# A change to a kernel

A Trainium2 kernel in raw Bass. Each change is traced through the code before it is run; then its result is given, and at the end why.

## The inputs

The reference program's inputs, by name, type and shape:

~~~text
L0_attn_x: float32 [4, 256, 256]
L0_attn_w_qkv: float32 [256, 768]
L0_attn_q_scale: float32 [16]
L0_attn_k_scale: float32 [16]
L0_attn_norm1_w: float32 [256]
L0_attn_norm2_w: float32 [256]
L0_attn_gg_w1: float32 [256, 64]
L0_attn_gg_w2: float32 [64, 1]
L0_attn_w_o: float32 [256, 256]
L0_attn_mem_w1: float32 [256, 1024]
L0_attn_mem_w2: float32 [1024, 256]
L0_attn_ffn_w1: float32 [256, 682]
L0_attn_ffn_w3: float32 [256, 682]
L0_attn_ffn_w2: float32 [682, 256]
L0_ffn_W_up: float32 [256, 256]
L0_ffn_W_down: float32 [256, 256]
L0_ffn_W_gate: float32 [8, 256]
L0_ffn_W_expert: float32 [256, 256]
L1_attn_W_DKV_w: float32 [64, 256]
L1_attn_W_DKV_b: float32 [64]
L1_attn_W_UK_w: float32 [2048, 64]
L1_attn_W_UK_b: float32 [2048]
L1_attn_W_UV_w: float32 [2048, 64]
L1_attn_W_UV_b: float32 [2048]
L1_attn_W_KR_w: float32 [64, 128]
L1_attn_W_KR_b: float32 [64]
L1_attn_W_DQ_w: float32 [192, 256]
L1_attn_W_DQ_b: float32 [192]
L1_attn_W_UQ_w: float32 [2048, 192]
L1_attn_W_UQ_b: float32 [2048]
L1_attn_W_QR_w: float32 [64, 128]
L1_attn_W_QR_b: float32 [64]
L1_attn_W_O_w: float32 [256, 2048]
L1_attn_W_O_b: float32 [256]
L1_ffn_gate_w: float32 [16, 256]
L1_ffn_w1: float32 [16, 352, 256]
L1_ffn_w2: float32 [16, 256, 176]
L1_ffn_shared_w1: float32 [704, 256]
L1_ffn_shared_w2: float32 [256, 352]
~~~

## The kernel

This version passes the check below. Parts that the changes do not touch are left out, as marked.

~~~python
from contextlib import ExitStack
import numpy as np
import concourse.bass as bass
from concourse import mybir
F32 = mybir.dt.float32
R32 = mybir.dt.float32r
BF16 = mybir.dt.bfloat16
I32 = mybir.dt.int32
ALU = mybir.AluOpType
ACT = mybir.ActivationFunctionType
AX_X = mybir.AxisListType.X
T = 1024
NT = T // 128
SLOT = 832
NRAW = 3
NPART = 4
NEG = -1.0e30
SM_OFF = {}
_at = 0
for _name, _n in (("ident", 128), ("cos", 32), ("sin", 32), ("qs", 16), ("ks", 16), ("dk", 2), ("dq", 2),
                  ("mh", 8), ("nw", 4), ("ggw2", 64), ("cb", 3), ("bo", 256), ("mask0", 512), ("mask1", 384)):
    SM_OFF[_name] = (_at, _at + _n)
    _at += _n
SM_N = _at
CHUNKS = [("qkv0", 832, True), ("qkv1", 832, True)]
# ... lines 26 to 33 left out
CH_OFF = {}
# ... lines 35 to 38 left out
W_N = _at
class Engine:
    def __init__(self, sem):
        self.sem, self.count, self.todo, self.seen = sem, 0, [], {}
    def wait(self, *tokens):
        for sem, value in tokens:
            if self.seen.get(id(sem), 0) < value:
                self.seen[id(sem)] = value
                self.todo.append(lambda e, s=sem, v=value: e.wait_ge(s, v))
    def op(self, f, *tokens, signal=True):
        self.wait(*tokens)
        if signal:
            self.count += 1
            self.todo.append(lambda e: f(e).then_inc(self.sem, 1))
            return (self.sem, self.count)
        self.todo.append(f)
        return None
    def dma(self, out, in_, sem, value, *tokens):
        self.wait(*tokens)
        self.todo.append(lambda e: e.dma_start(out, in_).then_inc(sem, 16))
        return (sem, value)
    def play(self, e):
        for f in self.todo:
            f(e)
class Slot:
    def __init__(self, *parts):
        self.parts, self.free = parts, ()
class Ring:
    def __init__(self, slots):
        self.slots, self.at = slots, 0
    def take(self):
        s = self.slots[self.at % len(self.slots)]
        self.at += 1
        assert s.free is not None
        free, s.free = s.free, None
        return s, free
def build(nc, x, w, sm, sel, out):
    outer = ExitStack()
    with outer:
        def sb(name, shape, dt=F32, ctx=outer):
            return ctx.enter_context(nc.sbuf_tensor(name, shape, dt))
        def semaphore(name):
            return outer.enter_context(nc.semaphore(name))
        banks = [outer.enter_context(nc.psum_tensor(f"ps{i}", [128, 512], F32)) for i in range(8)]
        bank_free = [()] * 8
        def bank_ring(ids):
            r = Ring([Slot(banks[i]) for i in ids])
            for s, i in zip(r.slots, ids):
                s.free = bank_free[i]
            return r
        def ring_done(r, ids):
            for s, i in zip(r.slots, ids):
                bank_free[i] = s.free
        pe = Engine(semaphore("s_pe"))
        dve = Engine(semaphore("s_dve"))
        act = Engine(semaphore("s_act"))
        pool = Engine(semaphore("s_pool"))
        sp = Engine(semaphore("s_sp"))
        XO = sb("XO", [128, NT, 256])
        X1 = sb("X1", [128, NT, 256])
        NB = sb("NB", [128, NT, 256])
        AO = sb("AO", [128, NT, 256])
        AT = (sb("ATh", [128, 2, T], R32), sb("ATl", [128, 2, T], R32))
        BT = (sb("BTh", [128, 2, T], R32), sb("BTl", [128, 2, T], R32))
        SM = sb("SM", [128, SM_OFF["mask0"][0]])
        sm_ = lambda n: SM[:, SM_OFF[n][0]:SM_OFF[n][1]]
        ident = sm_("ident")
        raws = [(sb(f"wr{i}", [128, SLOT]), semaphore(f"s_w{i}")) for i in range(NRAW)]
        parts = [(sb(f"wh{i}", [128, SLOT], R32), sb(f"wl{i}", [128, SLOT], R32)) for i in range(NPART)]
        NTW = (sb("NTh", [128, 8, 256], R32), sb("NTl", [128, 8, 256], R32))
        MTW = (sb("MTh", [128, 2, 1024], R32), sb("MTl", [128, 2, 1024], R32))
        RTW = (sb("RTh", [128, 2, 16], R32), sb("RTl", [128, 2, 16], R32))
# ... lines 111 to 118 left out
        s_in = semaphore("s_in")
        s_sm = semaphore("s_sm")
        s_out = semaphore("s_out")
        xv = x.rearrange("(t p) d -> p t d", p=128)
        s_x2 = semaphore("s_x2")
# ... lines 124 to 162 left out
        def chunk(name):
            i = index[name]
            if CHUNKS[i][2]:
                hi, lo = parts[part_of[i] % NPART]
                return hi, lo, split_done[i]
            return raws[i % NRAW][0], None, loaded[i]
        def chunk_done(name, token):
            i = index[name]
            if CHUNKS[i][2]:
                part_read[part_of[i]] = token
            else:
                raw_read[i] = token
            pump()
# ... lines 176 to 178 left out
        s_mk = semaphore("s_mk")
        masks = AO[:, :, :].rearrange("p t d -> p (t d)")[:, 0:896]
        t_mk = sp.dma(masks, sm[:, n_early:], s_mk, 16)
        def mm3(o, terms, *tokens, first=True, last=True, skip=False, signal=True):
            n = len(terms)
            pe.wait(*tokens)
            t = None
            for i, ((lh, ll), (rh, rl)) in enumerate(terms):
                for c, (a, b) in enumerate(((lh, rh), (lh, rl), (ll, rh))):
                    fin = i == n - 1 and c == 2
                    t = pe.op(lambda e, a=a, b=b, s=(first and i == 0 and c == 0), p=(last and fin):
                              e.matmul(o, a, b, start=s, stop=p, skip_group_check=skip), signal=fin and signal)
            return t
        def split_from(hi, lo, src, *tokens, scale=None):
            if scale is None:
                a = act.op(lambda e: e.copy(hi, src), *tokens)
                return dve.op(lambda e: e.tensor_tensor(lo, src, hi.bitcast(F32), ALU.subtract), a)
            a = act.op(lambda e: e.activation(hi, src, ACT.Copy, scale=scale), *tokens)
            return dve.op(lambda e: e.scalar_tensor_tensor(out=lo, in0=src, scalar=scale, in1=hi.bitcast(F32),
                                                           op0=ALU.mult, op1=ALU.subtract), a)
        def turn(src, dst, ring, half, ready, free=(), scale=None):
            done = []
            for k in range(2):
                s, fr = ring.take()
                b = s.parts[0]
                for c in range(4):
                    t = pe.op(lambda e, c=c, k=k, b=b: e.transpose(b[:, c * 128:(c + 1) * 128],
                              src[:, half * 4 + c, k * 128:(k + 1) * 128], ident), ready[c], t_sm, *fr,
                              signal=c == 3)
                sl = slice(half * 512, half * 512 + 512)
                t = split_from(dst[0][:, k, sl], dst[1][:, k, sl], b[:, :], t, *free,
                               scale=None if scale is None else scale[:, k:k + 1])
                s.free = (t,)
                done.append(t)
            return done[-1]
        def tilemean(src, half, ready):
            for c in range(4):
                t = half * 4 + c
                a = dve.op(lambda e, t=t: e.bn_stats(st[:, t, :], src[:, t, :]), ready[c], signal=True)
                a = dve.op(lambda e, t=t: e.bn_aggr(mv[:, t, :], st[:, t, :]), a)
            return a
        def rsqrt_small(o, i, *tokens):
            n = i.shape[-1]
            return pool.op(lambda e: e.tensor_tensor(o, i, negh[:, 0:n], ALU.pow), t_negh, *tokens)
        def rsqrt_newton(y, v, hx, tmp, *tokens):
            dve.op(lambda e: e.tensor_scalar(hx, v, -0.5, None, ALU.mult), *tokens)
            d = dve.op(lambda e: e.tensor_scalar(y.bitcast(I32), v.bitcast(I32), -0.5, 1597463007.0, ALU.mult, ALU.add))
            for _ in range(3):
                d = dve.op(lambda e: e.tensor_tensor(tmp, y, y, ALU.mult), d)
                d = dve.op(lambda e: e.tensor_tensor(tmp, tmp, hx, ALU.mult), d)
                d = dve.op(lambda e: e.scalar_tensor_tensor(out=y, in0=tmp, scalar=1.5, in1=y, op0=ALU.add,
                                                            op1=ALU.mult), d)
            return d
        def layernorm(src, dst, half, ready, free=()):
            a = tilemean(src, half, ready)
            hs = slice(half * 4, half * 4 + 4)
            a = dve.op(lambda e: e.tensor_scalar(ve[:, hs], mv[:, hs, 1], 1e-5, None, ALU.add), a)
            p = rsqrt_small(rs[:, hs], ve[:, hs], a)
            out_ = []
            for c in range(4):
                t = half * 4 + c
                out_.append(dve.op(lambda e, t=t: e.tensor_scalar(dst[:, t, :], src[:, t, :], mv[:, t, 0:1],
                                   rs[:, t:t + 1], ALU.subtract, ALU.mult), p, *free))
            return out_
        l0 = ExitStack()
        VK = sb("VK", [128, NT, 16 * 33], ctx=l0)
        QKT = sb("QKT", [128, 4, T], ctx=l0)
        KB = [sb("KB0", [128, 8, 256], ctx=l0)]
# ... lines 247 to 260 left out
        CT = sb("CT", [128, 2, 2, 16], ctx=lq)
        ST = sb("ST", [128, 2, 2, 16], ctx=lq)
# ... lines 263 to 327 left out
        def first_norm(half):
            hs = slice(half * 4, half * 4 + 4)
            xn[half] = layernorm(XO, X1, half, [t_x[half]] * 4)
            a = dve.op(lambda e, hs=hs: e.tensor_tensor(v2[:, hs], rs[:, hs], rs[:, hs], ALU.mult))
            a = dve.op(lambda e, hs=hs: e.tensor_tensor(v2[:, hs], v2[:, hs], mv[:, hs, 1], ALU.mult), a)
            a = dve.op(lambda e, hs=hs: e.tensor_scalar(v2[:, hs], v2[:, hs], 1e-6, None, ALU.add), a)
            p = rsqrt_small(r2[:, hs], v2[:, hs], a)
            rd0[half] = [dve.op(lambda e, t=t: e.tensor_scalar(NB[:, t, :], X1[:, t, :], r2[:, t:t + 1], None, ALU.mult), p,
                                xn[half][t % 4]) for t in range(half * 4, half * 4 + 4)]
        def first_turn(half):
            t_h[half] = turn(NB, AT, ring4, half, rd0[half], scale=sm_("nw")[:, 0:2])
# ... lines 339 to 345 left out
        def project(t):
# ... lines 347 to 359 left out
            QK, QS = s1.parts[0], s2.parts[0]
# ... lines 361 to 375 left out
        def head_norms(b):
            cs = slice(b * 64, b * 64 + 64)
            d = dve.op(lambda e: e.tensor_scalar(sso[:, cs], sso[:, cs], 1.0 / 16, 1e-6, ALU.mult, ALU.add), t_sq[2 * b + 1])
            t_rope[2 * b] = t_rope[2 * b + 1] = rsqrt_newton(rq[:, cs], sso[:, cs], hx[:, :], ntmp[:, :], d)
            ag = act.op(lambda e: e.activation(gt[:, 2 * b:2 * b + 2], gz[:, 2 * b:2 * b + 2], ACT.Tanh, scale=0.5),
                        t_gz[2 * b + 1])
            held[("g", b)] = dve.op(lambda e: e.scalar_tensor_tensor(out=gq[:, 2 * b:2 * b + 2], in0=gt[:, 2 * b:2 * b + 2],
                                    scalar=1.0, in1=sm_("dk"), op0=ALU.add, op1=ALU.mult), ag)
        def rotate(t):
# ... lines 385 to 387 left out
            QK, QS, QR = s1.parts[0], s2.parts[0], s3.parts[0]
# ... lines 389 to 403 left out
        def rotated(t):
            tt = t % 2
            s1, s2, s3, dc, pq = held[t]
            QS, QR = s2.parts[0], s3.parts[0]
# ... lines 408 to 454 left out
        SS = [sb(f"SS{i}", [128, 512], ctx=l0) for i in range(2)]
        PT = [sb(f"PT{i}", [128, 512], ctx=l0) for i in range(3)]
# ... lines 457 to 461 left out
        rS, rT, rO, rM = bank_ring((0, 1, 2)), bank_ring((3, 4)), bank_ring((5, 6)), bank_ring((7,))
# ... lines 463 to 481 left out
        def make_kb(b, g):
            s, fr = kbr.take()
            for h in range(8):
                eng = dve if h % 2 else pool
                tk = eng.op(lambda e, h=h, s=s: e.tensor_scalar(
                    s.parts[0][:, h, :], QKT[:, 2 + g, b * 256:(b + 1) * 256], sm_("mh")[:, h:h + 1], 0.0,
                    ALU.mult, ALU.add), t_qkt[2 * b], t_qkt[2 * b + 1], *fr)
                if h == 6:
                    tp = tk
            kb_now[(b, g)] = (s, (tp, tk))
# ... lines 492 to 534 left out
        def weigh(u, s4, a):
# ... lines 536 to 541 left out
            for i in range(nh):
                h = h0 + i
                o = bk[:, h * 33:(h + 1) * 33]
                H = 8 * g + h
# ... lines 546 to 572 left out
        def o_project(t, ring):
            hi, lo, tw = chunk("wo")
            s, fr = ring.take()
            b = s.parts[0]
            ts_ = slice(t * 128, (t + 1) * 128)
            p = mm3(b[:, 0:256], [((BT[0][:, k, ts_], BT[1][:, k, ts_]), (hi[:, k * 256:k * 256 + 256], lo[:, k * 256:k * 256 + 256]))
                                  for k in range(2)], tw, t_at[t // 4], *fr)
            t_ow[t] = act.op(lambda e: e.copy(AO[:, t, :], b[:, 0:256]), p)
            s.free = (t_ow[t],)
            if t == NT - 1:
                chunk_done("wo", p)
        def turn_qm(half, ring):
            t_qm[half] = turn(NB, AT, ring, half, t_ao[half * 4:half * 4 + 4])
        def turn_at(half, ring):
            t_at[half] = turn(AO, BT, ring, half, t_ao[half * 4:half * 4 + 4])
        fill = {29: lambda: turn_qm(0, rM), 31: lambda: turn_at(0, rM)}
# ... lines 589 to 614 left out
        HH = [(sb(f"HHh{i}", [128, 512], R32, ctx=mlp), sb(f"HHl{i}", [128, 512], R32, ctx=mlp)) for i in range(3)]
# ... lines 616 to 621 left out
        def run_mlp(names, gated, ring, xin, ready, before=(), after=lambda half: (), combine=None, lag=2, at={}):
# ... lines 623 to 643 left out
            def step(j, half):
# ... lines 645 to 660 left out
                A, B = s1.parts[0], s2.parts[0]
# ... lines 662 to 705 left out
        def ybank(t):
            return banks[t // 2][:, (t % 2) * 256:(t % 2) * 256 + 256]
        ring4 = bank_ring((4, 5, 6, 7))
        turn_qm(1, ring4)
        def second_half():
            turn_at(1, ring4)
            for t in range(4, 8):
                o_project(t, ring4)
        t_x1, t_xo, t_x, t_x2 = [None] * NT, [None] * NT, [None] * NT, [None] * NT
        t_hf, t_hm = [None, None], [None, None]
        def after_mem(half, y):
            def one(t):
                s1, f1 = t1r.take()
                A = s1.parts[0]
                a = act.op(lambda e: e.activation(A[:, 0:256], ybank(t), ACT.Tanh, scale=0.5), y[t | 1], *f1)
                bank_free[t // 2] = (a,)
                d = dve.op(lambda e: e.scalar_tensor_tensor(out=A[:, 0:256], in0=A[:, 0:256], scalar=1.0,
                           in1=AO[:, t, :], op0=ALU.add, op1=ALU.mult), a, t_ow[t])
                d = dve.op(lambda e: e.scalar_tensor_tensor(out=X1[:, t, :], in0=A[:, 0:256], scalar=0.5,
                           in1=X1[:, t, :], op0=ALU.mult, op1=ALU.add), d)
                s1.free = (d,)
                t_x1[t] = d
            def pair(c):
                one(half * 4 + c)
                one(half * 4 + c + 1)
            def norm():
                hs = slice(half * 4, half * 4 + 4)
                a = tilemean(X1, half, t_x1[half * 4:half * 4 + 4])
                a = dve.op(lambda e: e.tensor_tensor(v2[:, hs], mv[:, hs, 0], mv[:, hs, 0], ALU.mult), a)
                a = dve.op(lambda e: e.scalar_tensor_tensor(out=v2[:, hs], in0=v2[:, hs], scalar=1e-6,
                           in1=mv[:, hs, 1], op0=ALU.add, op1=ALU.add), a)
                p = rsqrt_small(r2[:, hs], v2[:, hs], a)
                norm.rd = [dve.op(lambda e, t=t: e.tensor_scalar(NB[:, t, :], X1[:, t, :], r2[:, t:t + 1], None, ALU.mult),
                                  p, t_qm[1]) for t in range(half * 4, half * 4 + 4)]
            def turned():
                for t in range(half * 4, half * 4 + 4):
                    t_xo[t] = pool.op(lambda e, t=t: e.tensor_tensor(XO[:, t, :], XO[:, t, :], X1[:, t, :], ALU.add),
                                      t_x1[t])
                t_hf[half] = turn(NB, BT, ring4, half, norm.rd, scale=sm_("nw")[:, 2:4])
# ... lines 745 to 747 left out
        def after_ffn(half, y):
            def add():
                for t in range(half * 4, half * 4 + 4):
                    t_x[t] = dve.op(lambda e, t=t: e.tensor_tensor(XO[:, t, :], XO[:, t, :], ybank(t), ALU.add),
                                    y[t | 1], t_xo[t])
                    bank_free[t // 2] = (t_x[t],)
            def norm():
                norm.rd = layernorm(XO, NB, half, t_x[half * 4:half * 4 + 4], free=(t_hf[half],))
            def turned():
                t_hn[half] = turn(NB, AT, ring4, half, norm.rd)
            return [add, norm, turned]
        rest = run_mlp([f"ffn{j}" for j in range(6)], True, ring4, BT, t_hf, before=rest, after=after_ffn)
# ... lines 760 to 763 left out
        t_rw = [None, None]
        t_hl = [None, None]
        def up(half):
            hi, lo, tw = chunk("up")
            sl = slice(half * 512, half * 512 + 512)
            for m in range(2):
                s, fr = ring4.take()
                b = s.parts[0]
                p = mm3(b[:, :], [((hi[:, m * 256 + k * 128:m * 256 + k * 128 + 128], lo[:, m * 256 + k * 128:m * 256 + k * 128 + 128]),
                                   (AT[0][:, k, sl], AT[1][:, k, sl])) for k in range(2)], tw, t_hn[half], *fr)
                a = act.op(lambda e, b=b, m=m: e.activation(BT[0][:, m, sl], b[:, :], ACT.Relu), p)
                d = dve.op(lambda e, b=b, m=m: e.scalar_tensor_tensor(
                    out=BT[1][:, m, sl], in0=b[:, :], scalar=0.0, in1=BT[0][:, m, sl].bitcast(F32), op0=ALU.max,
                    op1=ALU.subtract), a)
                s.free = (d,)
# ... lines 779 to 781 left out
        def expert(half):
            hi, lo, tw = chunk("exp")
            for t in range(half * 4, half * 4 + 4):
                s, fr = ring4.take()
                b = s.parts[0]
                ts_ = slice(t * 128, (t + 1) * 128)
                p = mm3(b[:, 0:264], [((AT[0][:, k, ts_], AT[1][:, k, ts_]), (hi[:, k * 264:k * 264 + 264], lo[:, k * 264:k * 264 + 264]))
                                      for k in range(2)], tw, t_hn[half], *fr)
                d = dve.op(lambda e, b=b, t=t: e.max(top[:, t, :], b[:, 256:264]), p)
                lg[t] = act.op(lambda e, b=b, t=t: e.copy(AO[:, t, :], b[:, 0:256]), d)
                s.free = (lg[t],)
            if half == 1:
                chunk_done("exp", p)
            h = slice(half * 4, half * 4 + 4)
            d = dve.op(lambda e: e.tensor_tensor(e2[:, 0, h], top[:, h, 1], top[:, h, 0], ALU.subtract), d)
            a = act.op(lambda e: e.activation(e2[:, 1, h], e2[:, 0, h], ACT.Exp), d)
            d = dve.op(lambda e: e.tensor_scalar(e2[:, 2, h], e2[:, 1, h], 1.0, None, ALU.add), a)
            d = dve.op(lambda e: e.reciprocal(e2[:, 3, h], e2[:, 2, h]), d)
            d = dve.op(lambda e: e.tensor_tensor(e2[:, 2, h], e2[:, 1, h], e2[:, 3, h], ALU.mult), d)
            t_rw[half] = dve.op(lambda e: e.tensor_tensor(e2[:, 0, h], e2[:, 2, h], e2[:, 3, h], ALU.add), d)
        def ffn_down(half):
            hi, lo, tw = chunk("down")
            for t in range(half * 4, half * 4 + 4):
                s, fr = ring4.take()
                b = s.parts[0]
                ts_ = slice(t * 128, (t + 1) * 128)
                p = mm3(b[:, 0:256], [((BT[0][:, k, ts_], BT[1][:, k, ts_]), (hi[:, k * 256:k * 256 + 256], lo[:, k * 256:k * 256 + 256]))
                                      for k in range(2)], tw, t_r[half], *fr)
                d = dve.op(lambda e, t=t: e.scalar_tensor_tensor(out=XO[:, t, :], in0=AO[:, t, :], scalar=e2[:, 0, t:t + 1],
# ... lines 811 to 816 left out
        def next_norm(half):
            next_norm.rd = layernorm(XO, NB, half, t_x2[half * 4:half * 4 + 4], free=(t_hn[half],))
        up(0)
        rest[0]()
# ... lines 821 to 826 left out
        expert(1)
        rd_l = [next_norm.rd, None]
        ffn_down(1)
        t_hl[0] = turn(NB, AT, ring4, 0, rd_l[0])
        next_norm(1)
        rd_l[1] = next_norm.rd
        ring_done(ring4, (4, 5, 6, 7))
        mlp_end = (last_of(pe), last_of(act), last_of(dve), last_of(pool))
        mlp.close()
        l1 = ExitStack()
        QH = [(sb(f"QHh{i}", [128, 8, 256], R32, ctx=l1), sb(f"QHl{i}", [128, 8, 256], R32, ctx=l1)) for i in range(2)]
        UT = (sb("UTh", [128, 8, 256], R32, ctx=l1), sb("UTl", [128, 8, 256], R32, ctx=l1))
        CD = (sb("CDh", [128, T], R32, ctx=l1), sb("CDl", [128, T], R32, ctx=l1))
        x1f = X1[:, :, :].rearrange("p t d -> p (t d)")
        aof = AO[:, :, :].rearrange("p t d -> p (t d)")
        CF = x1f[:, 0:1024]
        CN = x1f[:, 1024:1536].rearrange("p (t c) -> p t c", t=NT)
        rr = sb("rr", [128, NT, 16], ctx=l1)
        rrs = sb("rrs", [128, NT, 16], ctx=l1)
        PB = [sb(f"PB{i}", [128, 2, 256], ctx=l1) for i in range(3)]
        PN = [aof[:, i * 512:i * 512 + 512] for i in range(3)]
        sml = sb("sml", [128, 6, 10], ctx=l1)
        cb = sm_("cb")
        t_c, t_cq, t_cn, t_rr = [None, None], [None, None], [None, None], [None, None]
        SC = float(1.0 / np.sqrt(128.0))
        def latent(half, m, ring):
            hi, lo, tw = chunk("proj")
            sl = slice(half * 512, half * 512 + 512)
            s, fr = ring.take()
            b = s.parts[0]
            p = mm3(b[:, :], [((hi[:, k * 384 + m * 128:k * 384 + m * 128 + 128], lo[:, k * 384 + m * 128:k * 384 + m * 128 + 128]),
                               (AT[0][:, k, sl], AT[1][:, k, sl])) for k in range(2)], tw, t_hl[half], *fr)
            ho, lo2 = (CD[0][:, sl], CD[1][:, sl]) if m == 0 else (BT[0][:, m - 1, sl], BT[1][:, m - 1, sl])
            a = act.op(lambda e: e.activation(ho, b[:, :], ACT.Identity, bias=cb[:, m:m + 1]), p, *mlp_end)
            d = dve.op(lambda e: e.scalar_tensor_tensor(
                out=lo2, in0=b[:, :], scalar=cb[:, m:m + 1], in1=ho.bitcast(F32), op0=ALU.add, op1=ALU.subtract), a)
            if m == 0:
                d = dve.op(lambda e: e.tensor_scalar(CF[:, sl], b[:, :], cb[:, 0:1], None, ALU.add))
                t_c[half] = d
            s.free = (d,)
            t_cq[half] = d
            if half == 1 and m == 2:
                chunk_done("proj", p)
        def latent_rest(half, ring):
            s, fr = ring.take()
            b = s.parts[0]
            for c in range(4):
                p = pe.op(lambda e, c=c: e.transpose(b[:, c * 64:c * 64 + 64],
                          CF[0:64, half * 512 + c * 128:half * 512 + (c + 1) * 128], ident[0:64, 0:64]), t_c[half], *fr)
            hs = slice(half * 4, half * 4 + 4)
            for c in range(4):
                t = half * 4 + c
                ts_ = slice(t * 128, (t + 1) * 128)
                p = mm3(b[:, 256 + c * 16:256 + (c + 1) * 16], [((BT[0][:, k, ts_], BT[1][:, k, ts_]),
                        (RTW[0][:, k, :], RTW[1][:, k, :])) for k in range(2)], t_cq[half], fuse.done)
            t_cn[half] = act.op(lambda e: e.copy(CN[:, hs, :], b[:, 0:256].rearrange("p (t c) -> p t c", c=64)), p)
            a = dve.op(lambda e: e.tensor_copy(rr[:, hs, :], b[:, 256:320].rearrange("p (t h) -> p t h", h=16)), t_cn[half])
            t_rr[half] = dve.op(lambda e: e.tensor_scalar(rrs[:, hs, :], rr[:, hs, :], SC, None, ALU.mult), a)
            s.free = (a,)
        rS, rT, rU, rM = bank_ring((0, 1, 2)), bank_ring((3, 4)), bank_ring((5, 6)), bank_ring((7,))
        pbr = Ring([Slot(b) for b in PB])
        pnr = Ring([Slot(b) for b in PN])
        smr = Ring([Slot(sml[:, i, :]) for i in range(6)])
        qhr = Ring([Slot(*q) for q in QH])
        for r in (pbr, pnr, smr, qhr):
            for s in r.slots:
                s.free = mlp_end
        ut_free = [mlp_end]
        qh = {}
        tq = {}
        def latent_q(b, j2):
            if j2 == 0:
                qh[b] = qhr.take()
            sq, fq = qh[b]
            s, fr = rM.take()
            bk = s.parts[0]
            bs_ = slice(b * 256, b * 256 + 256)
            for i in range(2):
                j = 2 * j2 + i
                p = mm3(bk[:, i * 256:i * 256 + 256], [((MTW[0][:, k, j * 128:j * 128 + 128], MTW[1][:, k, j * 128:j * 128 + 128]),
                        (BT[0][:, k, bs_], BT[1][:, k, bs_])) for k in range(2)], t_cq[b // 2], fuse.done, *fr)
            t = split_from(sq.parts[0][:, 2 * j2:2 * j2 + 2, :].rearrange("p j n -> p (j n)"),
                           sq.parts[1][:, 2 * j2:2 * j2 + 2, :].rearrange("p j n -> p (j n)"), bk[:, :], p, *fq)
            s.free = (t,)
            tq[(b, j2)] = t
        def l1_scores(b, h):
            sq, _ = qh[b]
            j, o = h // 2, 64 * (h % 2)
            s, fr = rS.take()
            bk = s.parts[0]
            kv = [c[o:o + 64, b * 256:b * 256 + 256] for c in CD]
            for qt in range(2):
                p = mm3(bk[:, qt * 256:qt * 256 + 256], [(tuple(q[o:o + 64, j, qt * 128:qt * 128 + 128] for q in sq.parts), kv)],
                        tq[(b, j // 2)], t_c[b // 2], *fr)
            if h == 15:
                sq.free = (p,)
            v = bk[:, :].rearrange("p (q k) -> p q k", q=2)
            ss, fs = smr.take()
            m = ss.parts[0]
            d = dve.op(lambda e: e.tensor_reduce(m[:, 0:2], v, AX_X, ALU.max), p, *fs)
            rv, rsv = rr[:, 2 * b:2 * b + 2, h], rrs[:, 2 * b:2 * b + 2, h]
            d = dve.op(lambda e: e.tensor_tensor(m[:, 2:4], m[:, 0:2], rv, ALU.add), d, t_rr[b // 2])
            d = dve.op(lambda e: e.scalar_tensor_tensor(out=m[:, 4:6], in0=m[:, 2:4], scalar=-SC, in1=rsv, op0=ALU.mult,
                                                        op1=ALU.add), d)
            sp_, fp = pbr.take()
            P = sp_.parts[0]
            for qt in range(2):
                a = act.op(lambda e, qt=qt: e.activation(P[:, qt, :], v[:, qt, :], ACT.Exp, bias=m[:, 4 + qt:5 + qt], scale=SC,
                                                         accum_out=m[:, 6 + qt:7 + qt]), d, *fp)
            s.free = (a,)
            return ss, sp_, a
        def l1_norm(ss, sp_, a):
            m, P = ss.parts[0], sp_.parts[0]
            d = dve.op(lambda e: e.reciprocal(m[:, 8:10], m[:, 6:8]), a)
            for qt in range(2):
                d2 = dve.op(lambda e, qt=qt: e.tensor_scalar(P[:, qt, :], P[:, qt, :], m[:, 8 + qt:9 + qt], None, ALU.mult), d)
            ss.free = (d2,)
            return sp_, d2
        def l1_turns(b, h, sp_, d):
            s, fr = rT.take()
            bk = s.parts[0]
            P = sp_.parts[0]
            for kc in range(2):
                for qt in range(2):
                    p = pe.op(lambda e, kc=kc, qt=qt: e.transpose(bk[:, kc * 256 + qt * 128:kc * 256 + qt * 128 + 128],
                              P[:, qt, kc * 128:kc * 128 + 128], ident), d, *fr, signal=kc == 1 and qt == 1)
            sp_.free = (p,)
            s4, f4 = pnr.take()
            a = (act if h % 2 else act).op(lambda e: e.copy(s4.parts[0][:, :], bk[:, :]), p, *f4)
            s.free = (a,)
            return s4, a
        ub = {}
        ut_tok = {}
        def l1_weigh(b, h, s4, a):
            j, o = h // 2, 64 * (h % 2)
            if h % 2 == 0:
                ub[(b, j)] = rU.take()
            s, fr = ub[(b, j)]
            bk = s.parts[0]
            for kc in range(2):
                p = pe.op(lambda e, kc=kc: e.matmul(bk[o:o + 64, 0:256], CN[:, 2 * b + kc, :], s4.parts[0][:, kc * 256:kc * 256 + 256],
                                                    start=kc == 0, stop=kc == 1), a, t_cn[b // 2], *fr, signal=kc == 1)
            s4.free = (p,)
            if h % 2 == 1:
                t = split_from(UT[0][:, j, :], UT[1][:, j, :], bk[:, 0:256], p, *ut_free[0])
                s.free = (t,)
                ut_tok[b] = t
        t_x3 = [None] * NT
        def l1_out(b):
            s, fr = rM.take()
            bk = s.parts[0]
            for qt in range(2):
                qs_ = slice(qt * 128, qt * 128 + 128)
                p = mm3(bk[:, qt * 256:qt * 256 + 256], [((UT[0][:, j, qs_], UT[1][:, j, qs_]),
                        (NTW[0][:, j, :], NTW[1][:, j, :])) for j in range(8)], ut_tok[b], *fr)
            ut_free[0] = (p,)
            v = XO[:, 2 * b:2 * b + 2, :]
            d = dve.op(lambda e: e.tensor_tensor(v, v, bk[:, :].rearrange("p (t n) -> p t n", t=2), ALU.add), p)
            s.free = (d,)
            t_x3[2 * b] = t_x3[2 * b + 1] = dve.op(lambda e: e.tensor_tensor(
                v, v, bout[:, :].unsqueeze(1).to_broadcast([128, 2, 256]), ALU.add), d, fuse.bias)
        t_h4 = [None, None]
        rd4 = [None, None]
        def last_norm(half):
            rd4[half] = layernorm(XO, NB, half, t_x3[half * 4:half * 4 + 4], free=(t_hl[half],))
        def last_turn(half, ring):
            t_h4[half] = turn(NB, AT, ring, half, rd4[half], free=(t_cq[1],))
        for m in range(3):
            latent(0, m, rM)
        latent_rest(0, rM)
        for j2 in range(4):
            latent_q(0, j2)
        fill = {(0, 1): lambda: turn1(), (0, 3): lambda: latent(1, 0, rM), (0, 5): lambda: latent(1, 1, rM),
                (0, 7): lambda: latent(1, 2, rM), (0, 9): lambda: latent_rest(1, rM),
                (2, 5): lambda: last_norm(0), (2, 9): lambda: last_turn(0, rM)}
        def turn1():
            t_hl[1] = turn(NB, AT, rM, 1, rd_l[1])
        for b in range(3):
            for j2 in range(4):
                fill[(b, (10, 12, 14, 15)[j2] if b == 0 else (10, 11, 13, 14)[j2])] = lambda b=b, j2=j2: latent_q(b + 1, j2)
        us = [(b, h) for b in range(4) for h in range(16)]
        so_, to_ = {}, {}
        for i in range(len(us) + 4):
            if 0 <= i - 1 < len(us):
                so_[i - 1] = l1_norm(*so_[i - 1])
            if 0 <= i - 2 < len(us):
                to_[i - 2] = l1_turns(*us[i - 2], *so_[i - 2])
            if i < len(us):
                so_[i] = l1_scores(*us[i])
            if 0 <= i - 3 < len(us):
                l1_weigh(*us[i - 3], *to_[i - 3])
            if i < len(us) and us[i] in fill:
                fill[us[i]]()
            if 0 <= i - 4 < len(us) and us[i - 4][1] == 15:
                l1_out(us[i - 4][0])
        ring_done(rS, (0, 1, 2))
        ring_done(rT, (3, 4))
        ring_done(rU, (5, 6))
        ring_done(rM, (7,))
        l1_end = (last_of(pe), last_of(act), last_of(dve), last_of(pool))
        l1.close()
        m1 = ExitStack()
        T1 = [sb(f"U1{i}", [128, 512], ctx=m1) for i in range(2)]
        T2 = [sb(f"U2{i}", [128, 512], ctx=m1) for i in range(3)]
        HH = [(sb(f"VVh{i}", [128, 512], R32, ctx=m1), sb(f"VVl{i}", [128, 512], R32, ctx=m1)) for i in range(3)]
        SELf = sb("SELf", [32, 22 * 128], ctx=m1)
        SELr = sb("SELr", [32, 22 * 128], R32, ctx=m1)
# ... lines 1034 to 1039 left out
        cl = sb("cl", [128, NT, 32], ctx=m1)
        t1r = Ring([Slot(b) for b in T1])
        t2r = Ring([Slot(b) for b in T2])
        hr = Ring([Slot(*b) for b in HH])
        for r in (t1r, t2r, hr):
            for s in r.slots:
                s.free = l1_end
        s_sel = semaphore("s_sel")
        t_sel = sp.dma(SELf[:, :], sel, s_sel, 16, *l1_end)
        t_sel = pool.op(lambda e: e.tensor_scalar(SELr[:, :], SELf[:, :], 1.0, 0.0, ALU.mult, ALU.add), t_sel)
        ring4 = bank_ring((4, 5, 6, 7))
        t_ct = [None, None]
        t_pad = dve.op(lambda e: e.memset(pr[:, :, 16:24], -1.0), *l1_end)
        gates = {}
        def gate(half):
            hi, lo, tw = chunk("gate")
            s, fr = ring4.take()
            for c in range(4):
                ts_ = slice((half * 4 + c) * 128, (half * 4 + c + 1) * 128)
                p = mm3(s.parts[0][:, c * 16:(c + 1) * 16], [((AT[0][:, k, ts_], AT[1][:, k, ts_]),
                        (hi[:, k * 16:k * 16 + 16], lo[:, k * 16:k * 16 + 16])) for k in range(2)], tw, t_h4[half], *fr)
            if half == 1:
                chunk_done("gate", p)
            g3 = s.parts[0][:, 0:64].rearrange("p (t h) -> p t h", h=16)
            hs = slice(half * 4, half * 4 + 4)
            d = dve.op(lambda e: e.tensor_reduce(nm[:, 0, hs], g3, AX_X, ALU.max), p)
            d = dve.op(lambda e: e.tensor_tensor(pr[:, hs, 0:16], g3, nm[:, 0, hs].unsqueeze(2).to_broadcast([128, 4, 16]),
                                                 ALU.subtract), d)
            s.free = (d,)
            gates[half] = act.op(lambda e: e.activation(pr[:, hs, 0:16], pr[:, hs, 0:16], ACT.Exp), d)
        def route(half):
            hs = slice(half * 4, half * 4 + 4)
            d = dve.op(lambda e: e.tensor_reduce(nm[:, 1, hs], pr[:, hs, 0:16], AX_X, ALU.add), gates[half])
            d = dve.op(lambda e: e.reciprocal(nm[:, 2, hs], nm[:, 1, hs]), d)
            d = dve.op(lambda e: e.tensor_tensor(pr[:, hs, 0:16], pr[:, hs, 0:16],
                                                 nm[:, 2, hs].unsqueeze(2).to_broadcast([128, 4, 16]), ALU.mult), d)
            for t in range(half * 4, half * 4 + 4):
                m = dve.op(lambda e, t=t: e.max(tp8[:, t, :], pr[:, t, 0:16]), d)
            d = dve.op(lambda e: e.memset(tp8[:, hs, 6:8], -1.0), m)
            for t in range(half * 4, half * 4 + 4):
# ... lines 1080 to 1086 left out
        def spread(half):
            s, fr = ring4.take()
            for c in range(4):
                p = pe.op(lambda e, c=c: e.transpose(s.parts[0][0:32, c * 128:(c + 1) * 128],
                          cl[:, half * 4 + c, :], ident), gates[half], *fr)
            t_ct[half] = act.op(lambda e: e.copy(CTr[:, half * 512:half * 512 + 512], s.parts[0][0:32, :]), p)
            s.free = (t_ct[half],)
        def combine(b, j, sl, *fr):
            return pe.op(lambda e: e.matmul(b[:, :], SELr[:, j * 128:(j + 1) * 128], CTr[:, sl], start=True, stop=True),
                         t_sel, t_ct[sl.start // 512], *fr)
        ov = out.rearrange("(t p) d -> p t d", p=128)
        sent = []
        def after_moe(half, y):
            def one(c):
                t = half * 4 + c
                d = dve.op(lambda e: e.tensor_tensor(XO[:, t, :], XO[:, t, :], ybank(t), ALU.add), y[t | 1])
                sent.append(sp.dma(ov[:, t, :], XO[:, t, :], s_out, 16 * len(sent) + 16, d))
            return [lambda c=c: one(c) for c in range(4)]
        last_norm(1)
        gate(0)
        last_turn(1, ring4)
        route(0)
        rest = run_mlp([f"moe{j}" for j in range(25)], True, ring4, AT, t_h4, after=after_moe, combine=combine,
                       before=[lambda: gate(1)], at={(1, 0): lambda: route(1), (2, 0): lambda: spread(0),
                                                     (0, 1): lambda: spread(1)})
# ... lines 1112 to 1117 left out
            def _(e):
                sp.play(e)
            @block.tensor
            def _(e):
                pe.play(e)
            @block.vector
            def _(e):
                dve.play(e)
            @block.scalar
            def _(e):
                act.play(e)
            @block.gpsimd
            def _(e):
                pool.play(e)
def last_of(engine):
    return (engine.sem, engine.count)
def _layout(i):
    f = np.float32
    a = {k: np.asarray(v) for k, v in i.items()}
    def kmajor(m):
        return m.reshape(-1, 128, m.shape[-1]).transpose(1, 0, 2).reshape(128, -1)
    def pad(m, n, axis):
        w = [(0, 0)] * m.ndim
        w[axis] = (0, n - m.shape[axis])
        return np.pad(m, w)
# ... lines 1143 to 1178 left out
    def put(name, v):
        sm[:, SM_OFF[name][0]:SM_OFF[name][1]] = v
# ... lines 1181 to 1183 left out
    fr = (np.arange(256, dtype=f)[:, None] * inv[None, :]).astype(f).astype(np.float64)
    fr = np.concatenate([fr, fr], 1)
# ... lines 1186 to 1208 left out
    put("mask0", np.tile(m0, (1, 4)))
    put("mask1", np.tile(m1, (1, 2)))
# ... lines 1211 to 1215 left out
def kernel(**inputs):
    import concourse.bacc as _bacc
    from concourse import mybir as _mybir
    from concourse.bass_utils import run_bass_kernel_spmd as _run
    nc = _bacc.Bacc("TRN2", target_bir_lowering=False, num_devices=1)
    arrays = {f"in_{k}": np.ascontiguousarray(v) for k, v in _layout(inputs).items()}
    args = [nc.dram_tensor(k, v.shape, _mybir.dt.from_np(v.dtype), kind="ExternalInput").ap() for k, v in arrays.items()]
    o = nc.dram_tensor("out_dram", (T, 256), F32, kind="ExternalOutput").ap()
    build(nc, *args, o)
    r = _run(nc, [arrays], core_ids=[0])
    return r.results[0]["out_dram"].reshape(4, 256, 256)
~~~

## The check

Each version is built for the chip and then run in the instruction-level simulator with its race detector on. The run must end, and the outputs must be finite and agree with the reference within bounds. A version can fail by a data race, a semaphore race, a deadlock, NaN or inf, wrong values, a read of memory that it has not written, or a refusal by the build. The simulator fills memory that was never written with NaN and refuses most reads of bytes that still belong to an earlier tile.

## Change 1, to the kernel above

~~~diff
--- before.py
+++ after.py
@@ -843,9 +843,9 @@
         CN = x1f[:, 1024:1536].rearrange("p (t c) -> p t c", t=NT)
         rr = sb("rr", [128, NT, 16], ctx=l1)
         rrs = sb("rrs", [128, NT, 16], ctx=l1)
-        PB = [sb(f"PB{i}", [128, 2, 256], ctx=l1) for i in range(3)]
-        PN = [aof[:, i * 512:i * 512 + 512] for i in range(3)]
-        sml = sb("sml", [128, 6, 10], ctx=l1)
+        PB = [sb(f"PB{i}", [128, 4, 256], ctx=l1) for i in range(3)]
+        PN = [aof[:, i * 512:i * 512 + 512] for i in range(4)]
+        sml = sb("sml", [128, 4, 20], ctx=l1)
         cb = sm_("cb")
         t_c, t_cq, t_cn, t_rr = [None, None], [None, None], [None, None], [None, None]
         SC = float(1.0 / np.sqrt(128.0))
@@ -886,12 +886,11 @@
         rS, rT, rU, rM = bank_ring((0, 1, 2)), bank_ring((3, 4)), bank_ring((5, 6)), bank_ring((7,))
         pbr = Ring([Slot(b) for b in PB])
         pnr = Ring([Slot(b) for b in PN])
-        smr = Ring([Slot(sml[:, i, :]) for i in range(6)])
+        smr = Ring([Slot(sml[:, i, :]) for i in range(4)])
         qhr = Ring([Slot(*q) for q in QH])
         for r in (pbr, pnr, smr, qhr):
             for s in r.slots:
                 s.free = mlp_end
-        ut_free = [mlp_end]
         qh = {}
         tq = {}
         def latent_q(b, j2):
@@ -909,68 +908,81 @@
                            sq.parts[1][:, 2 * j2:2 * j2 + 2, :].rearrange("p j n -> p (j n)"), bk[:, :], p, *fq)
             s.free = (t,)
             tq[(b, j2)] = t
-        def l1_scores(b, h):
+        def l1_scores(b, j):
             sq, _ = qh[b]
-            j, o = h // 2, 64 * (h % 2)
-            s, fr = rS.take()
-            bk = s.parts[0]
-            kv = [c[o:o + 64, b * 256:b * 256 + 256] for c in CD]
-            for qt in range(2):
-                p = mm3(bk[:, qt * 256:qt * 256 + 256], [(tuple(q[o:o + 64, j, qt * 128:qt * 128 + 128] for q in sq.parts), kv)],
-                        tq[(b, j // 2)], t_c[b // 2], *fr)
-            if h == 15:
-                sq.free = (p,)
-            v = bk[:, :].rearrange("p (q k) -> p q k", q=2)
             ss, fs = smr.take()
             m = ss.parts[0]
-            d = dve.op(lambda e: e.tensor_reduce(m[:, 0:2], v, AX_X, ALU.max), p, *fs)
-            rv, rsv = rr[:, 2 * b:2 * b + 2, h], rrs[:, 2 * b:2 * b + 2, h]
-            d = dve.op(lambda e: e.tensor_tensor(m[:, 2:4], m[:, 0:2], rv, ALU.add), d, t_rr[b // 2])
-            d = dve.op(lambda e: e.scalar_tensor_tensor(out=m[:, 4:6], in0=m[:, 2:4], scalar=-SC, in1=rsv, op0=ALU.mult,
+            m4 = lambda c: m[:, 4 * c:4 * c + 4]
+            got = []
+            for i in range(2):
+                o = 64 * i
+                s, fr = rS.take()
+                bk = s.parts[0]
+                kv = [c[o:o + 64, b * 256:b * 256 + 256] for c in CD]
+                for qt in range(2):
+                    p = mm3(bk[:, qt * 256:qt * 256 + 256], [(tuple(q[o:o + 64, j, qt * 128:qt * 128 + 128] for q in sq.parts), kv)],
+                            tq[(b, j // 2)], t_c[b // 2], *fr)
+                v = bk[:, :].rearrange("p (q k) -> p q k", q=2)
+                d = dve.op(lambda e, i=i, v=v: e.tensor_reduce(m[:, 2 * i:2 * i + 2], v, AX_X, ALU.max), p, *fs)
+                got.append((s, v))
+            if j == 7:
+                sq.free = (p,)
+            rv, rsv = (a[:, 2 * b:2 * b + 2, 2 * j:2 * j + 2].rearrange("p t h -> p h t") for a in (rr, rrs))
+            m3 = lambda c: m4(c).rearrange("p (h t) -> p h t", h=2)
+            d = dve.op(lambda e: e.tensor_tensor(m3(1), m3(0), rv, ALU.add), d, t_rr[b // 2])
+            d = dve.op(lambda e: e.scalar_tensor_tensor(out=m3(2), in0=m3(1), scalar=-SC, in1=rsv, op0=ALU.mult,
                                                         op1=ALU.add), d)
             sp_, fp = pbr.take()
             P = sp_.parts[0]
-            for qt in range(2):
-                a = act.op(lambda e, qt=qt: e.activation(P[:, qt, :], v[:, qt, :], ACT.Exp, bias=m[:, 4 + qt:5 + qt], scale=SC,
-                                                         accum_out=m[:, 6 + qt:7 + qt]), d, *fp)
-            s.free = (a,)
+            for i, (s, v) in enumerate(got):
+                for qt in range(2):
+                    c = 2 * i + qt
+                    a = act.op(lambda e, c=c, qt=qt, v=v: e.activation(P[:, c, :], v[:, qt, :], ACT.Exp, bias=m[:, 8 + c:9 + c],
+                                                                       scale=SC, accum_out=m[:, 12 + c:13 + c]), d, *fp)
+                s.free = (a,)
             return ss, sp_, a
         def l1_norm(ss, sp_, a):
             m, P = ss.parts[0], sp_.parts[0]
-            d = dve.op(lambda e: e.reciprocal(m[:, 8:10], m[:, 6:8]), a)
-            for qt in range(2):
-                d2 = dve.op(lambda e, qt=qt: e.tensor_scalar(P[:, qt, :], P[:, qt, :], m[:, 8 + qt:9 + qt], None, ALU.mult), d)
-            ss.free = (d2,)
-            return sp_, d2
-        def l1_turns(b, h, sp_, d):
-            s, fr = rT.take()
+            d = dve.op(lambda e: e.reciprocal(m[:, 16:20], m[:, 12:16]), a)
+            ready = []
+            for c in range(4):
+                t = pool.op(lambda e, c=c: e.tensor_scalar(P[:, c, :], P[:, c, :], m[:, 16 + c:17 + c], 1.0, ALU.mult,
+                                                           ALU.mult), d)
+                if c % 2:
+                    ready.append(t)
+            ss.free = (t,)
+            return sp_, ready
+        def l1_turns(b, j, sp_, ready):
+            P = sp_.parts[0]
+            got = []
+            for i in range(2):
+                s, fr = rT.take()
+                bk = s.parts[0]
+                for kc in range(2):
+                    for qt in range(2):
+                        p = pe.op(lambda e, kc=kc, qt=qt, bk=bk, i=i: e.transpose(
+                            bk[:, kc * 256 + qt * 128:kc * 256 + qt * 128 + 128],
+                            P[:, 2 * i + qt, kc * 128:kc * 128 + 128], ident), ready[i], *fr, signal=kc == 1 and qt == 1)
+                s4, f4 = pnr.take()
+                a = act.op(lambda e, s4=s4, bk=bk: e.copy(s4.parts[0], bk[:, :]), p, *f4)
+                s.free = (a,)
+                got.append((s4, a))
+            sp_.free = (p,)
+            return got
+        ut_free = [mlp_end]
+        ut_tok = {}
+        def l1_weigh(b, j, got):
+            s, fr = rU.take()
             bk = s.parts[0]
-            P = sp_.parts[0]
-            for kc in range(2):
-                for qt in range(2):
-                    p = pe.op(lambda e, kc=kc, qt=qt: e.transpose(bk[:, kc * 256 + qt * 128:kc * 256 + qt * 128 + 128],
-                              P[:, qt, kc * 128:kc * 128 + 128], ident), d, *fr, signal=kc == 1 and qt == 1)
-            sp_.free = (p,)
-            s4, f4 = pnr.take()
-            a = (act if h % 2 else act).op(lambda e: e.copy(s4.parts[0][:, :], bk[:, :]), p, *f4)
-            s.free = (a,)
-            return s4, a
-        ub = {}
-        ut_tok = {}
-        def l1_weigh(b, h, s4, a):
-            j, o = h // 2, 64 * (h % 2)
-            if h % 2 == 0:
-                ub[(b, j)] = rU.take()
-            s, fr = ub[(b, j)]
-            bk = s.parts[0]
-            for kc in range(2):
-                p = pe.op(lambda e, kc=kc: e.matmul(bk[o:o + 64, 0:256], CN[:, 2 * b + kc, :], s4.parts[0][:, kc * 256:kc * 256 + 256],
-                                                    start=kc == 0, stop=kc == 1), a, t_cn[b // 2], *fr, signal=kc == 1)
-            s4.free = (p,)
-            if h % 2 == 1:
-                t = split_from(UT[0][:, j, :], UT[1][:, j, :], bk[:, 0:256], p, *ut_free[0])
-                s.free = (t,)
-                ut_tok[b] = t
+            for i, (s4, a) in enumerate(got):
+                o = 64 * i
+                for kc in range(2):
+                    p = pe.op(lambda e, kc=kc, o=o, s4=s4: e.matmul(bk[o:o + 64, 0:256], CN[:, 2 * b + kc, :],
+                              s4.parts[0][:, kc * 256:kc * 256 + 256], start=kc == 0, stop=kc == 1),
+                              a, t_cn[b // 2], *fr, signal=kc == 1)
+                s4.free = (p,)
+            ut_tok[b] = split_from(UT[0][:, j, :], UT[1][:, j, :], bk[:, 0:256], p, *ut_free[0])
+            s.free = (ut_tok[b],)
         t_x3 = [None] * NT
         def l1_out(b):
             s, fr = rM.take()
@@ -996,15 +1008,22 @@
         latent_rest(0, rM)
         for j2 in range(4):
             latent_q(0, j2)
-        fill = {(0, 1): lambda: turn1(), (0, 3): lambda: latent(1, 0, rM), (0, 5): lambda: latent(1, 1, rM),
-                (0, 7): lambda: latent(1, 2, rM), (0, 9): lambda: latent_rest(1, rM),
-                (2, 5): lambda: last_norm(0), (2, 9): lambda: last_turn(0, rM)}
-        def turn1():
-            t_hl[1] = turn(NB, AT, rM, 1, rd_l[1])
+        def turn1(k):
+            s, fr = rM.take()
+            bk = s.parts[0]
+            for c in range(4):
+                t = pe.op(lambda e, c=c: e.transpose(bk[:, c * 128:(c + 1) * 128], NB[:, 4 + c, k * 128:(k + 1) * 128],
+                                                     ident), rd_l[1][c], *fr, signal=c == 3)
+            t_hl[1] = split_from(AT[0][:, k, 512:1024], AT[1][:, k, 512:1024], bk[:, :], t)
+            s.free = (t_hl[1],)
+        fill = {(0, 0): [lambda: turn1(0)], (0, 1): [lambda: turn1(1)], (0, 2): [lambda: latent(1, 0, rM)],
+                (0, 3): [lambda: latent(1, 1, rM)], (0, 4): [lambda: latent(1, 2, rM)],
+                (0, 5): [lambda: latent_rest(1, rM)],
+                (2, 4): [lambda: last_norm(0)], (2, 6): [lambda: last_turn(0, rM)]}
         for b in range(3):
             for j2 in range(4):
-                fill[(b, (10, 12, 14, 15)[j2] if b == 0 else (10, 11, 13, 14)[j2])] = lambda b=b, j2=j2: latent_q(b + 1, j2)
-        us = [(b, h) for b in range(4) for h in range(16)]
+                fill.setdefault((b, 4 + j2), []).append(lambda b=b, j2=j2: latent_q(b + 1, j2))
+        us = [(b, j) for b in range(4) for j in range(8)]
         so_, to_ = {}, {}
         for i in range(len(us) + 4):
             if 0 <= i - 1 < len(us):
@@ -1013,12 +1032,13 @@
                 to_[i - 2] = l1_turns(*us[i - 2], *so_[i - 2])
             if i < len(us):
                 so_[i] = l1_scores(*us[i])
+            if 0 <= i - 4 < len(us) and us[i - 4][1] == 7:
+                l1_out(us[i - 4][0])
             if 0 <= i - 3 < len(us):
-                l1_weigh(*us[i - 3], *to_[i - 3])
-            if i < len(us) and us[i] in fill:
-                fill[us[i]]()
-            if 0 <= i - 4 < len(us) and us[i - 4][1] == 15:
-                l1_out(us[i - 4][0])
+                l1_weigh(*us[i - 3], to_[i - 3])
+            if i < len(us):
+                for f in fill.get(us[i], ()):
+                    f()
         ring_done(rS, (0, 1, 2))
         ring_done(rT, (3, 4))
         ring_done(rU, (5, 6))
~~~

### Trace

1. The hunks, in order.
 - PB grows to [128, 4, 256], PN to four 512-column views of AO, and sml to 4 slots of 20 columns.
 - smr takes 4 slots; the first `ut_free` line goes, and it is defined again lower down.
 - l1_scores, l1_norm, l1_turns and l1_weigh now work on head pairs (b, j). They use rS (banks 0-2), rT (3, 4), rU (5, 6), and pool for the normalisation.
 - turn1 is rewritten as two calls on rM (bank 7), one per k; fill holds lists, and latent_q(b+1, j2) moves to (b, 4+j2).
 - The main loop runs 32 units; l1_out moves ahead of l1_weigh, and fill goes last.

2. Views and bounds. AO is [128, 8, 256], 2048 columns, and PN slot 3 is `aof[:, 1536:2048]`, inside it. Those are AO tiles 6 and 7, written by `lg[t]` in expert(1) and read in ffn_down(1). Both were queued before mlp_end, which is the slot's first free token, so reuse is ordered. In sml, m4(0) to m4(4) cover columns 0-19 exactly: max, sum, bias, accum, reciprocal.

3. Space. PB adds 3 x 2048 = 6144 bytes and sml goes from 240 to 320. Printed persistent tensors: 32768 (XO, X1, NB, AO) + 32768 (AT, BT) + 2252 (SM) + 9984 (raws) + 26624 (parts) + 16384 + 16384 + 256 = 137420. The l1 tensors: 32768 + 16384 + 8192 + 512 + 512 + 12288 + 320 = 70976. The sum is 208396 against about 212992 usable, leaving 4596 for lines 111-118, which are left out. The small statistics tensors and a 1024-byte bout would fit, but this stays partly open.

4. Ring discipline (`assert s.free is not None`).
 - rS: trip i takes two of three slots and frees both after the exps.
 - pbr: scores(i) takes after turns(i-2) freed, so two are held at most of three.
 - pnr: trip i takes two slots while pair i-3 still holds two; weigh(i-4) freed the others in trip i-1. Four suffice.
 - smr: l1_norm frees one trip later. rU and rT free within their function.
 - qhr: latent_q(2,0) at (1,4) takes slot 0, freed at (0,7).
 No assertion fires.

5. Scores arithmetic. The column of m for head i and query tile qt is 2i+qt; m3 views it as (h, t), and rv is rearranged to (h, t), so shapes agree at [128, 2, 2]. Exp reads bias column 8+c and writes accum 12+c. The single `d` given to later operations is the newest dve token, so both reductions are covered. The reciprocal waits on the last exp, and act counts in order.

6. Pool normalisation. `pool.op(... e.tensor_scalar(P[:, c, :], ...))` has only SBUF operands, legal for that engine. It waits on the reciprocal, itself after the exps. PE waits on ready[i]. When P is reused, act waits on sp_.free, the last transpose. For m, the next dve write waits on the last pool token through `*fs`. These close.

7. Weigh and out. l1_out(b) now precedes weigh(b+1, 0), so the latter's split gets ut_free from the reader of UT. The two heads of a pair write partitions 0-63 and 64-127 of one bank, each chain with its own start; separate quadrants, so the flags do not interfere. split_from waits on the last p. Closed.

8. turn1, bank 7. The new code is `s, fr = rM.take()` followed by
 `t = pe.op(lambda e, c=c: e.transpose(bk[:, c * 128:(c + 1) * 128], ..., ident), rd_l[1][c], *` and nothing more: the argument list printed is `rd_l[1][c], signal=c == 3`. `fr` is taken and never passed. The old turn passed `ready[c], t_sm, *fr`. Is t_sm missed? PE met it in earlier turns, so no. Is fr supplied by another wait?

9. First trip by hand. rM's one slot was last used by latent_q(0, 3): PE fills bank 7, act copies hi from `bk[:, :]`, dve subtracts reading the same bank, and s.free = (t,). PE's waits since then come from l1_scores(0, 0): tq[(0, 0)], t_c[0], and rS's free tokens for banks 0 and 1.
 - tq[(0, 0)] is the split of j2 = 0. PE had already waited for j2 = 2's split before filling j2 = 3, so that wait adds nothing.
 - t_c[0] is older still; the bank 0 and 1 tokens come from work before this section.
 - rd_l[1] is the output of next_norm(1), made before mlp_end.
 So no wait covers j2 = 3's split. After the score matmuls PE goes straight to transposing NB into bank 7 while act and dve may still be reading latent_q(0, 3)'s result.

10. Second trip. turn1(1) comes at i = 1, after l1_scores(0, 1). That takes rS slots 2 and 0; slot 0's token is an exp of trip 0, queued on act before turn1(0)'s hi copy. It therefore does not cover turn1(0)'s copy or subtract. PE again overwrites bank 7 without waiting for its readers. latent(1, 0) at (0, 2) does pass `*fr`, and there the order returns.

11. Consequence. The Trainium skill's PSUM page says TensorE writing while another engine accesses the same bank and quadrant raises a collision, and that the hardware neither arbitrates nor stalls. Here nothing orders the write against two reads, whatever the timing, so a detector working from semaphores sees it. Late reads would also put NB values in QH, but the unordered accesses come first.

12. Weighing. Space is a small open doubt, at build time. The rings, head pairing and pool work close. The dropped `fr` in turn1 leaves bank 7's write unordered against the act and dve reads, at two places and on every schedule. The forecast is a data race on PSUM bank 7.

Verdict before the run: it fails with a data race (chance of passing: 4 in 100).

### Result

The version passed the check.

## Why change 1 passed

A near version failed with a data race:

~~~text
RaceCondition: Single-core race (core 0)
WRITE(UTh) without proper synchronization with prior op READ(UTh) which is PE instruction #1962, but this WRITE is only synchronized with PE instructions through #1960.
Prior Instruction I-2561 :  PE Matmult out=[dt.float32@ps7_set:[[512, 128], [1, 256]]] in=[dt.float32r@NTl_set:[[2048, 128], [1, 256]], dt.float32r@UTh_set:[[2048, 128], [1, 128]]] start_tensor_calc=False stop_tensor_calc=False tile_size=(128, 128) tile_position=(0, 0) 
Current Instruction I-7728 : ACT TensorCopy wait:S[s_pe]>=488 out=[dt.float32r@UTh_set:[[2048, 128], [1, 256]]] in=[dt.float32@ps5_set:[[512, 128], [1, 256]]]  update:S[s_act]++1
~~~

From that version to this one:

~~~diff
--- before.py
+++ after.py
@@ -1033,4 +1033,6 @@
             if i < len(us):
                 so_[i] = l1_scores(*us[i])
+            if 0 <= i - 4 < len(us) and us[i - 4][1] == 7:
+                l1_out(us[i - 4][0])
             if 0 <= i - 3 < len(us):
                 l1_weigh(*us[i - 3], to_[i - 3])
@@ -1038,6 +1040,4 @@
                 for f in fill.get(us[i], ()):
                     f()
-            if 0 <= i - 4 < len(us) and us[i - 4][1] == 7:
-                l1_out(us[i - 4][0])
         ring_done(rS, (0, 1, 2))
         ring_done(rT, (3, 4))
~~~

The place most easily broken is the reuse of UT between query blocks. With head pairs, every `l1_weigh` ends in `split_from(UT[0][:, j, :], UT[1][:, j, :], bk[:, 0:256], p, *ut_free[0])`.

In the trip i = 8b + 11, `us[i - 4]` is (b, 7) and `us[i - 3]` is (b + 1, 0). So `l1_out(b)`, which reads UT, falls in the same trip as the first overwrite of UT. The new code calls `l1_out` first; it sets `ut_free[0] = (p,)`, and the split then waits for the last matmul that reads UT.

The near version called `l1_out` after `l1_weigh`, so the split took an older token. Its message names this pair: a PE matmul reading UTh with NTl, found only in `l1_out`, and an ACT copy from ps5 into UTh, synchronized through PE #1960 while the reader is #1962. Which block it was is not printed.

The rule comes from the code and the message: a wait covers only the tokens that exist when the operation is recorded. The kernel before the change also called `l1_out` last, but split only at `h % 2 == 1`, so head 0 of the next block wrote nothing to UT in that trip.

turn1 is ordered too: its transposes carry `rd_l[1][c], *fr`.

On a chip. No chip run of this version is shown, and a pass in the simulator leaves that open.

The trace in hindsight. The forecast was wrong. Step 8 misread the diff: it gave the argument list as `rd_l[1][c], signal=c == 3` and said that `fr` is never passed. The printed line is `ident), rd_l[1][c], *fr, signal=c == 3)`. Reading that line to its end shows that PE waits for the previous readers of bank 7.

Steps 9 to 11 built the race on this misquotation and fall with it, and so does the finding in step 12. Step 9 looked for some other wait to stand in for one that is printed. Step 10 set latent(1, 0) apart for passing `*fr`, though turn1 passes it as well.

Step 7 did meet the real risk and closed it correctly, but briefly: it did not count the trip in which the two calls meet. The byte sums of step 3 and the ring counts of step 4 recount correctly.

To carry over. When units of a software pipeline are merged, recount in which trip the reader of a shared buffer and the next block's first writer meet, and check that the reader sets its free token before the writer takes it. Before calling a wait missing, read the call's argument list to its end.
